# A change to a kernel

A Trainium2 kernel in raw Bass. Each change is traced through the code before it is run; then its result is given, and at the end why.

## The inputs

From the reference program:

~~~python
kernel_name = 'mk_conv_seq_d2_conv_nchw512_r2_0c22c0'
~~~

The reference program's inputs, by name, type and shape:

~~~text
x: float32 [4, 256, 32, 32]
L0_conv_Wb: float32 [256, 256]
L0_conv_Wc: float32 [256, 256]
L0_conv_Wd: float32 [256, 256]
L0_conv_gamma: float32 [1]
L1_conv_gamma: float32 [256]
L1_conv_beta: float32 [256]
L1_conv_wq: float32 [256, 256]
L1_conv_bq: float32 [256]
L1_conv_wk: float32 [256, 256]
L1_conv_bk: float32 [256]
L1_conv_wv: float32 [256, 256]
L1_conv_bv: float32 [256]
L1_conv_wp: float32 [256, 256]
L1_conv_bp: float32 [256]
~~~

## The kernel

This version passes the check below. Parts that the changes do not touch are left out, as marked.

~~~python
from contextlib import ExitStack
import concourse.bass as bass
from concourse import mybir
F32 = mybir.dt.float32
F32R = mybir.dt.float32r
ALU = mybir.AluOpType
ACT = mybir.ActivationFunctionType
AX_X = mybir.AxisListType.X
P = 128
IMAGES = 4
C = 256
KT = C // P
N = 1024
H = 512
NT = N // P
HEADS = 4
HD = C // HEADS
PAIRS = HEADS // 2
GROUP = C // 32
EPS = 1e-5
QSCALE = HD ** -0.5
T0_IMAGE = NT
T1_IMAGE = HEADS * NT
T1_BASE = IMAGES * T0_IMAGE
LAG = 2
FIRST_A = ["a0", "a1", "a2", "a3"]
D_STEPS = [1, 2, 4, 5]
TAIL0 = ["av0", "t6", ("av1", 0, 2), "t7", ("av1", 1, 2), "av2", "next_a0", ("av3", 0, 3), "next_a1",
         ("av3", 1, 3), "next_a2", ("av3", 2, 3), "next_a3"]
TAIL0_LAST = ["av0", "t6", "next_qk0", ("av1", 0, 2), "t7", ("av1", 1, 2), "next_qk1", ("av2", 0, 2),
              "next_qk2", ("av2", 1, 2), "next_qk3", ("av3", 0, 2), "next_qk4", ("av3", 1, 2),
              "s0", "next_qk5", "s1"]
TILES0 = ("t6", "t7", "s0", "s1")
def ends(parts):
    return [g if isinstance(g, str) else g[0] for g in parts if isinstance(g, str) or g[1] == g[2] - 1]
D_GROUPS = ["d0", "d1", "d2", "d3"]
PARTS0 = D_GROUPS + [g for g in TAIL0 if g not in TILES0]
PARTS0_LAST = ["gn0", "gn1"] + D_GROUPS + [g for g in TAIL0_LAST if g not in TILES0]
LAYER0 = ends(PARTS0)
STEPS1 = {
    0: ["first_qk6"], 1: ["qk7"], 2: ["v0"], 3: ["v1"], 5: ["v2"], 6: ["v3"],
    7: ["prev_out2"], 9: [("prev_out3", 0, 3)], 10: [("prev_out3", 1, 3)],
    11: [("prev_out3", 2, 3)], 13: ["first_gn0"], 15: ["first_gn1"],
    21: ["next_qk0"], 22: ["out0"], 23: ["next_qk1"], 25: ["next_qk2"], 26: ["next_qk3"],
    27: ["out1"], 29: ["next_qk4"], 30: ["next_qk5"], 31: ["next_qk6"],
}
AV_PARTS = 4
for step in range(T1_IMAGE):
    head_half = (step // AV_PARTS - 1) % 8
    av = ("prev_" if step < AV_PARTS else "") + f"av{head_half}"
    STEPS1.setdefault(step, []).append((av, step % AV_PARTS, AV_PARTS))
PARTS1 = [g for step in range(T1_IMAGE) for g in STEPS1[step]]
LAYER1 = ends(PARTS1)
PAIR_ENDS = ["prev_av7", "av1", "av3", "av5"]
SUM_BEHIND, PAIR_BEHIND = 1, 2
STEP_EPILOGUE = [("prev_out2", 0, 2), "prev_av7", ("prev_out2", 1, 2), "prev_out3"]
NORM_STEPS0 = [3, 4, 5, 6]
NORM_STEPS1 = [7, 10, 14, 17]
X_HALVES = 2
def of_image(parts, first=False, last=False):
    def has(name):
        return not ((first and name.startswith("prev_")) or (last and name.startswith("next_"))
                    or (not first and name.startswith("first_")))
    return [g for g in parts if has(g if isinstance(g, str) else g[0])]
STRETCHES = {"first_a": (FIRST_A, 1), "layer0": (PARTS0, IMAGES - 1), "layer0_last": (PARTS0_LAST, 1),
             "layer1_first": (of_image(PARTS1, first=True), 1), "layer1": (of_image(PARTS1), IMAGES - 2),
             "layer1_last": (of_image(PARTS1, last=True), 1), "epilogue": (STEP_EPILOGUE, 1)}
def place_groups():
    last_in = {0: 0, 1: 1}
    places, bases, base = {}, {}, KT
    for stretch, (parts, times) in STRETCHES.items():
        names = ends(parts)
        for _ in range(times):
            running, place = {}, {}
            for g in parts:
                name, part, of = (g, 0, 1) if isinstance(g, str) else g
                if part == 0:
                    bank = min((b for b in last_in if b not in running.values()), key=last_in.get)
                    running[name], place[name] = bank, (bank, last_in[bank] - base)
                if part == of - 1:
                    last_in[running.pop(name)] = base + names.index(name)
            assert places.setdefault(stretch, place) == place
            bases.setdefault(stretch, base)
            base += len(names)
    return places, bases
PLACES, BASES = place_groups()
class Plan:
    def __init__(self, stretch, repeat=0):
        self.names = ends(STRETCHES[stretch][0])
        self.places = PLACES[stretch]
        self.base = BASES[stretch] + len(self.names) * repeat
        self.first, self.last = stretch == "layer1_first", stretch == "layer1_last"
    def has(self, name):
        return name in self.names
    def number(self, name):
        return self.base + self.names.index(name)
    def bank(self, name):
        return self.places[name][0]
    def before(self, name):
        return self.base + self.places[name][1]
    def until(self, name, kinds):
        return sum(n.removeprefix("prev_").removeprefix("next_").removeprefix("first_").startswith(kinds)
                   for n in self.names[:self.names.index(name) + 1])
def plan0(i, last=False):
    return Plan("layer0_last") if last else Plan("layer0", i)
def plan1(i):
    if isinstance(i, int) and i == 0:
        return Plan("layer1_first")
    if isinstance(i, int) and i == IMAGES - 1:
        return Plan("layer1_last")
    return Plan("layer1", i - 1)
EXP_CREDIT = 2
TRANS_CREDIT = 4
SPLIT_CREDIT = 2
GROUP_CREDIT = 6
EVAC_CREDIT = 2
FREE_CREDIT = 1
BQ, BK, BV, BP, GNW, GNB, GAMMA = 0, 2, 4, 6, 8, 10, 12
NVEC = 13
GN_SETS = [(0, IMAGES - 1), (IMAGES - 1, IMAGES)]
WEIGHTS = ["b", "c", "d", "q", "k", "v", "p"]
LATER_WEIGHTS = WEIGHTS[2:]
def products(his, los):
    (ah, bh), (al, bl) = his, los
    return [(ah, bh), (al, bh), (ah, bl)]
def build(nc, x, weights, vecs, out):
    y_dram = nc.dram_tensor("y_scratch", (IMAGES, KT, P, N), F32, kind="Internal").ap()
    ctx = ExitStack()
    with ctx:
        def sb(name, shape, dt=F32, scope=ctx):
            return scope.enter_context(nc.sbuf_tensor(name, shape, dt))
        def sem(name):
            return ctx.enter_context(nc.semaphore(name))
# ... lines 134 to 148 left out
        rowsum = sb("rowsum", [P, 2])
        rsum = sb("rsum", [P, 2])
        w_hi = {w: sb(f"w{w}_hi", [P, KT, C], F32R) for w in "dqkvp"}
        w_lo = {w: sb(f"w{w}_lo", [P, KT, C], F32R) for w in "dqkvp"}
# ... lines 153 to 162 left out
        pt_lo = sb("pt_lo", [P, 2, NT, H], F32R)
        prob = sb("prob", [P, 2, N])
        h_hi = sb("h_hi", [P, KT, N], F32R)
        h_lo = sb("h_lo", [P, KT, N], F32R)
# ... lines 167 to 181 left out
        k_st = sb("k_st", [P, 2, HEADS, N], F32R)
        qk = sb("qk", [P, 2, 2, H], F32R)
        v_st = sb("v_st", [P, NT, HEADS, 2, HD], F32R)
        o_sum = sb("o_sum", [P, 2, H])
        o_hi = sb("o_hi", [P, KT, H], F32R)
        o_lo = sb("o_lo", [P, KT, H], F32R)
        y_res = sb("y_res", [P, 2, H])
        scores = ctx.enter_context(nc.psum_tensor("scores", [P, 2, N], F32))
        trans = ctx.enter_context(nc.psum_tensor("trans", [P, 2, H], F32))
        acc = ctx.enter_context(nc.psum_tensor("acc", [P, 2, H], F32))
        consts_ready = sem("consts_ready")
        vec_loaded = sem("vec_loaded")
        w_loaded = sem("w_loaded")
        later_loaded = sem("later_loaded")
        w_high = sem("w_high")
        w_split = sem("w_split")
        x_loaded = [sem("x_loaded0"), sem("x_loaded1")]
        x_high = sem("x_high")
        x_split = sem("x_split")
        res_loaded = sem("res_loaded")
        y_ready = sem("y_ready")
        y_stored = sem("y_stored")
        scores_ready = sem("scores_ready")
        max_ready = sem("max_ready")
        exp_ready = sem("exp_ready")
        rsum_ready = sem("rsum_ready")
        prob_ready = sem("prob_ready")
        transposed = sem("transposed")
        pt_high = sem("pt_high")
        pt_split = sem("pt_split")
        acc_done = sem("acc_done")
        acc_high = sem("acc_high")
        acc_evac = sem("acc_evac")
        gn_chain = sem("gn_chain")
        gn_var_ready = sem("gn_var_ready")
        gn_root_ready = sem("gn_root_ready")
        gn_stats = sem("gn_stats")
        gn_dev_ready = sem("gn_dev_ready")
        gn_affine = sem("gn_affine")
        y_loaded = sem("y_loaded")
        h_full = sem("h_full")
        h_high = sem("h_high")
        h_split = sem("h_split")
        qk_stacked = [sem("qk_stacked0"), sem("qk_stacked1")]
        o_part = sem("o_part")
        o_high = sem("o_high")
        o_split = sem("o_split")
        yres_loaded = sem("yres_loaded")
        out_stored = sem("out_stored")
        pool_steps = sem("pool_steps")
        plan_first_a, plan_epilogue = Plan("first_a"), Plan("epilogue")
        CHUNK_DMA = 4 * 16
        QK_IMAGE = 4 * CHUNK_DMA
        def head_outputs(step):
            return [name for name in ends(step) if "av" in name]
        def other_groups(step):
            return [name for name in ends(step) if "av" not in name]
        def h_difference(engine, c):
            k, half = c // 2, c % 2
            cols = slice(half * H, (half + 1) * H)
            engine.tensor_tensor(h_lo[:, k, cols], y_in[:, k, half, :], h_hi[:, k, cols].bitcast(F32),
                                 ALU.subtract).then_inc(h_split, 1)
        def pair_difference(engine, pair):
            engine.tensor_tensor(o_lo[:, pair, :], o_sum[:, pair, :], o_hi[:, pair, :].bitcast(F32),
                                 ALU.subtract).then_inc(o_split, 1)
        def flat(ap):
            return ap.rearrange("p a b -> p (a b)")
        def pt_block(buf, half_slot, t, h):
            return buf[:, half_slot, 4 * h:4 * h + 4, (t % 4) * P:(t % 4 + 1) * P]
        def d_part(buf, n):
            return buf[:, 2 * n:2 * n + 2, :].rearrange("p a b -> p (a b)")
        def qk_bias(r):
            return vec[:, BK + r // 4:BK + r // 4 + 1] if r % 4 >= 2 else bq8[:, r // 4:r // 4 + 1]
        block = ctx.enter_context(nc.Block())
        @block.sync
# ... lines 257 to 261 left out
            def load_x(i):
                for half in range(X_HALVES):
                    cols = slice(half * H, (half + 1) * H)
                    sp.dma_start(x_raw[:, :, cols], x[i, :, :, cols].rearrange("k p n -> p k n")).then_inc(x_loaded[half], 16)
# ... lines 266 to 269 left out
            def evacuated(plan, name):
                sp.wait_ge(acc_evac, EVAC_CREDIT + plan.number(name) + 1)
# ... lines 272 to 284 left out
            def load_y(i):
                sp.dma_start(y_in[:, :, :, :], y_dram[i].rearrange("k p (a n) -> p k a n", a=2)).then_inc(y_loaded, 16)
# ... lines 287 to 307 left out
            def load_residual(i, half):
                sp.wait_ge(out_stored, FREE_CREDIT + 64 * i + 32 * half)
                for o in range(2):
                    sp.dma_start(y_res[:, o, :], y_dram[i, o, :, half * H:(half + 1) * H]).then_inc(yres_loaded, 16)
            def store(plan, name, i):
                n = int(name[-1])
                evacuated(plan, name)
                sp.dma_start(out[i, n % 2, :, (n // 2) * H:(n // 2 + 1) * H], y_res[:, n % 2, :]).then_inc(out_stored, 16)
            def image1(i):
                plan = plan1(i)
                if plan.first:
                    restack(plan, "first_qk6")
                    sp.wait_ge(y_stored, FREE_CREDIT + IMAGES * 64)
                restack(plan, "qk7")
                if not plan.last:
                    sp.wait_ge(h_split, 4 * i + 4)
                    load_y(i + 1)
                if not plan.first:
                    store(plan, "prev_out2", i - 1)
                    store(plan, "prev_out3", i - 1)
                load_residual(i, 0)
                for name in plan.names:
                    if name.startswith("next_qk"):
                        restack(plan, name)
                    elif name.startswith("out"):
                        store(plan, name, i)
                load_residual(i, 1)
# ... lines 335 to 342 left out
        def _(pool):
# ... lines 344 to 356 left out
            def wait_scalar(semaphore, value):
                pool.wait_ge(semaphore, value)
                pool.sem_inc(pool_steps, 1)
            def normalise(t0, t):
                wait_scalar(rsum_ready, t0 + t + 1)
                p = prob[:, t % 2, :]
                nc.gpsimd.tensor_scalar(p, p, rsum[:, t % 2:t % 2 + 1], 1.0, ALU.mult, ALU.mult)\
                    .then_inc(prob_ready, 1)
            def norm_chunk(n, c):
                k, half = c // 2, c % 2
                if c == 0:
                    wait_scalar(y_loaded, 16 * n + 16)
                    wait_scalar(gn_affine, n + 1)
                y = y_in[:, k, half, :]
                nc.gpsimd.tensor_scalar(y, y, gn_now[:, k:k + 1], gn_now[:, KT + k:KT + k + 1],
                                        ALU.mult, ALU.add).then_inc(h_full, 1)
            def norm_chunk_low(n, c):
                pool.wait_ge(h_high, 4 * n + c + 1)
                h_difference(nc.gpsimd, c)
            def norm_root(n):
                images = slice(*GN_SETS[n])
                pool.wait_ge(gn_var_ready, n + 1)
                nc.gpsimd.tensor_tensor(gn_root[:, images, :], gn_var[:, images, :], minus_half[:, images, :],
                                        ALU.pow).then_inc(gn_root_ready, 1)
            def norm_step(n, s):
                if s - 2 in NORM_STEPS1:
                    norm_chunk_low(n, NORM_STEPS1.index(s - 2))
                if s in NORM_STEPS1:
                    norm_chunk(n, NORM_STEPS1.index(s))
            with pool.Fori(0, IMAGES - 1) as i:
                for t in range(T0_IMAGE):
                    normalise(T0_IMAGE * i, t)
            for t in range(T0_IMAGE):
                if t == 2:
                    norm_root(0)
                normalise(T0_IMAGE * (IMAGES - 1), t)
                if t in NORM_STEPS0:
                    norm_chunk(0, NORM_STEPS0.index(t))
            normalise(T1_BASE, 0)
            def pair_low(i, j):
                pool.wait_ge(o_high, 4 * i + j // 2 + 1)
                pair_difference(nc.gpsimd, (j // 2) % 2)
            def pairs_of(i, names):
                for name in names:
                    if name in PAIR_ENDS:
                        pair_low(i - 1 if name == "prev_av7" else i, int(name[-1]))
            def image1(i):
                plan = plan1(i)
                for s in range(T1_IMAGE):
                    if s + 1 < T1_IMAGE or not plan.last:
                        normalise(T1_BASE + T1_IMAGE * i, s + 1)
                    if plan.first and s == 17:
                        norm_root(1)
                    if not plan.last:
                        norm_step(i + 1, s)
                    if s >= PAIR_BEHIND:
                        pairs_of(i, [name for name in head_outputs(STEPS1[s - PAIR_BEHIND]) if plan.has(name)])
            image1(0)
            with pool.Fori(1, IMAGES - 1) as i:
                image1(i)
            image1(IMAGES - 1)
        @block.scalar
        def _(act):
            act.sem_inc(exp_ready, EXP_CREDIT)
            def wait_acc(number):
                act.wait_ge(acc_done, GROUP_CREDIT + number + 1)
            def exp(t0, t):
                act.wait_ge(max_ready, t0 + t + 1)
                act.wait_ge(transposed, TRANS_CREDIT + 2 * (t0 + t) - 2)
                nc.scalar.activation(prob[:, t % 2, :], scores[:, t % 2, :], ACT.Exp,
                                     bias=negmax[:, t % 2:t % 2 + 1], scale=1.0,
                                     accum_out=rowsum[:, t % 2:t % 2 + 1]).then_inc(exp_ready, 1)
            def trans_high(t0, t, av_before):
                if t % 4 == 0 and av_before is not None:
                    wait_acc(av_before)
                for h in range(2):
                    act.wait_ge(transposed, TRANS_CREDIT + 2 * (t0 + t) + h + 1)
                    nc.scalar.activation(pt_block(pt_hi, (t // 4) % 2, t, h),
                                         trans[:, h, :].rearrange("p (j n) -> p j n", n=P),
                                         ACT.Copy).then_inc(pt_high, 1)
            def weight_high(w):
                nc.scalar.activation(flat(w_hi[w]), flat(w_raw[w]), ACT.Copy,
                                     scale=QSCALE if w == "q" else 1.0).then_inc(w_high, 1)
            def x_part_high(i, half):
                act.wait_ge(x_loaded[half], 16 * i + 16)
                cols = slice(half * H, (half + 1) * H)
                nc.scalar.activation(x_hi[:, :, cols], x_raw[:, :, cols], ACT.Copy).then_inc(x_high, 1)
            def high(dst, plan, name):
                wait_acc(plan.number(name))
                nc.scalar.activation(dst, acc[:, plan.bank(name), :], ACT.Copy).then_inc(acc_high, 1)
            def a_high(plan, name):
                a = int(name[-1])
                high(a_hi[:, a % 2, (a // 2) * H:(a // 2 + 1) * H], plan, name)
# ... lines 450 to 462 left out
            def chunk_high(plan, name, i):
                r = int(name[-1])
                act.wait_ge(qk_stacked[r % 2], FREE_CREDIT + QK_IMAGE * i + CHUNK_DMA * (r // 2))
                wait_acc(plan.number(name))
                nc.scalar.activation(qk[:, r % 2, 0, :], acc[:, plan.bank(name), :], ACT.Identity,
                                     bias=qk_bias(r), scale=1.0).then_inc(acc_high, 1)
            def norm_chunk_high(n, c):
                k, half = c // 2, c % 2
                act.wait_ge(h_full, 4 * n + c + 1)
                nc.scalar.activation(h_hi[:, k, half * H:(half + 1) * H], y_in[:, k, half, :], ACT.Copy)\
                    .then_inc(h_high, 1)
            def image0(i, last):
                plan, t0 = plan0(i, last), T0_IMAGE * i
                def trans(t):
                    before = BASES["layer0"] + len(LAYER0) * (i - 1) + LAYER0.index("av3" if t >= 4 else "av1")
                    trans_high(t0, t, before)
# ... lines 479 to 503 left out
            def values_high(plan, name):
                v = int(name[-1])
                wait_acc(plan.number(name))
                for j in range(2):
                    ins = nc.scalar.activation(
                        v_st[:, 2 * v + j, :, 0, :],
                        acc[:, plan.bank(name), j * C:(j + 1) * C].rearrange("p (h d) -> p h d", d=HD), ACT.Copy)
                ins.then_inc(acc_high, 1)
            def output_rows(plan, name, i):
                j = int(name[-1])
                pair = (j // 2) % 2
                rows = slice((j % 2) * HD, (j % 2 + 1) * HD)
                wait_acc(plan.number(name))
                if j % 2 == 0:
                    act.wait_ge(o_split, FREE_CREDIT + 4 * i + max(j // 2 - 1, 0))
                nc.scalar.activation(o_sum[rows, pair, :], acc[HD:2 * HD, plan.bank(name), :], ACT.Identity,
                                     bias=vec[rows, BV + pair:BV + pair + 1], scale=1.0).then_inc(o_part, 1)
            def pair_high(plan, name, i):
                pair = (int(name[-1]) // 2) % 2
                act.wait_ge(acc_evac, EVAC_CREDIT + plan.number(name) + 1)
                nc.scalar.activation(o_hi[:, pair, :], o_sum[:, pair, :], ACT.Copy).then_inc(o_high, 1)
            def pairs_of(plan, step, i):
                for name in ends(step):
                    if plan.has(name) and name in PAIR_ENDS:
                        pair_high(plan, name, i - 1 if name == "prev_av7" else i)
            def evacuate(plan, names, i):
                for name in names:
                    if not plan.has(name):
                        continue
                    if name.startswith("next_qk"):
                        chunk_high(plan, name, i + 1)
                    elif name.startswith(("qk", "first_qk")):
                        chunk_high(plan, name, i)
                    elif name.startswith("v"):
                        values_high(plan, name)
                    elif name == "prev_av7":
                        output_rows(plan, name, i - 1)
                    elif name.startswith("av"):
                        output_rows(plan, name, i)
            exp(T1_BASE, 1)
            def image1(i):
                plan, t1 = plan1(i), T1_BASE + T1_IMAGE * i
                for s in range(T1_IMAGE):
                    j = s // 4
                    if j >= 2:
                        before = plan.number(f"av{j - 2}")
                    elif plan.first:
                        before = None
                    elif j == 1:
                        before = plan.number("prev_av7")
                    else:
                        before = plan.base - (LAYER1[::-1].index("av6") + 1)
                    if s >= SUM_BEHIND:
                        evacuate(plan, head_outputs(STEPS1[s - SUM_BEHIND]), i)
                    if s >= PAIR_BEHIND:
                        pairs_of(plan, STEPS1[s - PAIR_BEHIND], i)
                    trans_high(t1, s, before)
                    if s + LAG < T1_IMAGE or not plan.last:
                        exp(t1, s + LAG)
                    if not plan.last and s - 1 in NORM_STEPS1:
                        norm_chunk_high(i + 1, NORM_STEPS1.index(s - 1))
                    evacuate(plan, other_groups(STEPS1[s]), i)
                evacuate(plan, head_outputs(STEPS1[T1_IMAGE - 1]), i)
            image1(0)
            with act.Fori(1, IMAGES - 1) as i:
                image1(i)
            image1(IMAGES - 1)
            evacuate(plan_epilogue, ends(STEP_EPILOGUE), IMAGES)
            pairs_of(plan_epilogue, STEP_EPILOGUE, IMAGES)
        @block.vector
        def _(dve):
            dve.sem_inc(acc_evac, EVAC_CREDIT)
            dve.sem_inc(pt_split, SPLIT_CREDIT)
            def row_max(t0, t):
                dve.wait_ge(scores_ready, t0 + t + 1)
                nc.vector.tensor_reduce(negmax[:, t % 2:t % 2 + 1], scores[:, t % 2, :], AX_X, ALU.max,
                                        negate=True).then_inc(max_ready, 1)
            def recip(t0, t):
                dve.wait_ge(exp_ready, EXP_CREDIT + t0 + t + 1)
                nc.vector.reciprocal(rsum[:, t % 2:t % 2 + 1], rowsum[:, t % 2:t % 2 + 1]).then_inc(rsum_ready, 1)
            def trans_low(t0, t):
                for h in range(2):
                    dve.wait_ge(pt_high, 2 * (t0 + t) + h + 1)
                    slot = (t // 4) % 2
                    nc.vector.tensor_tensor(pt_block(pt_lo, slot, t, h),
                                            trans[:, h, :].rearrange("p (j n) -> p j n", n=P),
                                            pt_block(pt_hi, slot, t, h).bitcast(F32),
                                            ALU.subtract).then_inc(pt_split, 1)
            def wait_acc(number):
                dve.wait_ge(acc_done, GROUP_CREDIT + number + 1)
            links = [0]
            def link(instructions):
                for ins in instructions:
                    ins.then_inc(gn_chain, 1)
                links[0] += len(instructions)
                dve.wait_ge(gn_chain, links[0])
            def norm_channels(n):
                first, end = GN_SETS[n]
                for m in range(KT * first, KT * end):
                    nc.vector.bn_aggr(gn_mv[:, m // KT, m % KT, :], y_stats[:, m * 12:(m + 1) * 12])\
                        .then_inc(gn_stats, 1)
            def norm_deviations(n, plan, name="gn0"):
                images = slice(*GN_SETS[n])
                size = GN_SETS[n][1] - GN_SETS[n][0]
                avg = acc[:, plan.bank(name), 0:size * KT * 2].rearrange("p (i k v) -> p i k v", k=KT, v=2)
                wait_acc(plan.number(name))
                nc.vector.tensor_copy(gn_mean[:, images, :], avg[:, :, :, 0]).then_inc(gn_chain, 1)
                links[0] += 1
                nc.vector.tensor_copy(gn_var[:, images, :], avg[:, :, :, 1]).then_inc(acc_evac, 1)
                dve.wait_ge(gn_chain, links[0])
                link([nc.vector.tensor_tensor(gn_dev[:, images, :], gn_mv[:, images, :, 0], gn_mean[:, images, :],
                                              ALU.subtract)])
                nc.vector.tensor_tensor(gn_sqdev[:, images, :], gn_dev[:, images, :], gn_dev[:, images, :],
                                        ALU.mult).then_inc(gn_dev_ready, 1)
            def norm_variance(n, plan, name="gn1"):
                images = slice(*GN_SETS[n])
                size = GN_SETS[n][1] - GN_SETS[n][0]
                dev = acc[:, plan.bank(name), 0:size * KT].rearrange("p (i k) -> p i k", k=KT)
                wait_acc(plan.number(name))
                dve.wait_ge(acc_evac, EVAC_CREDIT + plan.number(name.replace("1", "0")) + 1)
                nc.vector.scalar_tensor_tensor(gn_var[:, images, :], dev, EPS, gn_var[:, images, :],
                                               ALU.add, ALU.add).then_inc(acc_evac, 1)
                dve.wait_ge(acc_evac, EVAC_CREDIT + plan.number(name) + 1)
                dve.sem_inc(gn_var_ready, 1)
            def norm_affine(n):
                first, end = GN_SETS[n]
                dve.wait_ge(gn_root_ready, n + 1)
                images = range(first, end)
                link([nc.vector.tensor_tensor(gn_scale[:, m, 0:KT], gn_root[:, m, :], vec[:, GNW:GNW + KT],
                                              ALU.mult) for m in images])
                link([nc.vector.tensor_tensor(gn_scale[:, m, KT:2 * KT], gn_mean[:, m, :],
                                              gn_scale[:, m, 0:KT], ALU.mult) for m in images])
                link([nc.vector.tensor_tensor(gn_scale[:, m, KT:2 * KT], vec[:, GNB:GNB + KT],
                                              gn_scale[:, m, KT:2 * KT], ALU.subtract) for m in images])
            def norm_low(c):
                dve.wait_ge(h_high, c + 1)
                h_difference(nc.vector, c)
            def norm_next(m):
                nc.vector.tensor_copy(gn_now[:, :], gn_scale[:, m, :]).then_inc(gn_affine, 1)
            def weight_low(w):
                dve.wait_ge(w_high, WEIGHTS.index(w) + 1)
                nc.vector.scalar_tensor_tensor(flat(w_lo[w]), flat(w_raw[w]), QSCALE if w == "q" else 1.0,
                                               flat(w_hi[w]).bitcast(F32), ALU.mult, ALU.subtract).then_inc(w_split, 1)
            def x_part_low(i, half):
                dve.wait_ge(x_high, X_HALVES * i + half + 1)
                cols = slice(half * H, (half + 1) * H)
                nc.vector.tensor_tensor(x_lo[:, :, cols], x_raw[:, :, cols], x_hi[:, :, cols].bitcast(F32),
                                        ALU.subtract).then_inc(x_split, 1)
            def low(lo, hi, plan, name, highs):
                dve.wait_ge(acc_high, highs)
                nc.vector.tensor_tensor(lo, acc[:, plan.bank(name), :], hi.bitcast(F32),
                                        ALU.subtract).then_inc(acc_evac, 1)
            def a_low(plan, name, highs):
                a = int(name[-1])
                cols = slice((a // 2) * H, (a // 2 + 1) * H)
                low(a_lo[:, a % 2, cols], a_hi[:, a % 2, cols], plan, name, highs)
# ... lines 660 to 671 left out
            dve.wait_ge(vec_loaded, 16)
            nc.vector.tensor_scalar(bq8[:, :], vec[:, BQ:BQ + 2], QSCALE, None, ALU.mult).then_inc(w_split, 1)
            HIGH0 = KT + len(FIRST_A)
            KINDS0, KINDS1 = ("d", "a0", "a1", "a2", "a3", "qk"), ("v", "qk")
            HIGH_IMAGE0 = plan0(0).until(LAYER0[-1], KINDS0)
            HIGH_LAYER0 = HIGH0 + HIGH_IMAGE0 * (IMAGES - 1) + plan0(IMAGES - 1, True).until("next_qk5", KINDS0)
            HIGH_IMAGE1 = plan1(1).until(plan1(1).names[-1], KINDS1)
            def chunk_low(plan, name, highs):
                r = int(name[-1])
                dve.wait_ge(acc_high, highs)
                nc.vector.scalar_tensor_tensor(qk[:, r % 2, 1, :], acc[:, plan.bank(name), :], qk_bias(r),
                                               qk[:, r % 2, 0, :].bitcast(F32),
                                               ALU.add, ALU.subtract).then_inc(acc_evac, 1)
            def image0(i, last):
                plan, t0 = plan0(i, last), T0_IMAGE * i
                highs = HIGH0 + HIGH_IMAGE0 * i
                def result(a):
                    if a == 0:
                        dve.wait_ge(res_loaded, 64 * i + 64)
                    wait_acc(plan.number(f"av{a}"))
                    nc.vector.scalar_tensor_tensor(y_out[:, a, :], acc[:, plan.bank(f"av{a}"), :],
                                                   vec[:, GAMMA:GAMMA + 1], y_out[:, a, :],
                                                   ALU.mult, ALU.add).then_inc(acc_evac, 1)
                    dve.wait_ge(acc_evac, EVAC_CREDIT + plan.number(f"av{a}") + 1)
                    col = ((i * KT + a % 2) * 2 + a // 2) * 6
                    nc.vector.bn_stats(y_stats[:, bass.ds(col, 6)], y_out[:, a, :]).then_inc(y_ready, 1)
                if last:
                    dve.wait_ge(y_ready, 4 * (IMAGES - 1))
# ... lines 700 to 721 left out
                for name in ends(TAIL0_LAST if last else TAIL0):
# ... lines 723 to 727 left out
                    elif name.startswith("t"):
                        trans_low(t0, n)
                        if name == "t7" and not last:
                            for half in range(X_HALVES):
                                x_part_low(i + 1, half)
                    elif name.startswith("av"):
                        result(n)
                    elif name.startswith("next_a"):
                        a_low(plan, name, highs + plan.until(name, KINDS0))
                    else:
                        chunk_low(plan, name, highs + plan.until(name, KINDS0))
            with dve.Fori(0, IMAGES - 1) as i:
                image0(i, False)
            image0(IMAGES - 1, True)
            dve.wait_ge(y_ready, 4 * IMAGES)
            norm_channels(1)
            def values_low(plan, name, highs):
                v = int(name[-1])
                dve.wait_ge(acc_high, highs)
                for j in range(2):
                    ins = nc.vector.tensor_tensor(
                        v_st[:, 2 * v + j, :, 1, :],
                        acc[:, plan.bank(name), j * C:(j + 1) * C].rearrange("p (h d) -> p h d", d=HD),
                        v_st[:, 2 * v + j, :, 0, :].bitcast(F32), ALU.subtract)
                ins.then_inc(acc_evac, 1)
            def output_add(plan, name, i):
                j = int(name[-1])
                pair = (j // 2) % 2
                rows = slice((j % 2) * HD, (j % 2 + 1) * HD)
                dve.wait_ge(o_part, 8 * i + j + 1)
                nc.vector.tensor_tensor(o_sum[rows, pair, :], acc[0:HD, plan.bank(name), :],
                                        o_sum[rows, pair, :], ALU.add).then_inc(acc_evac, 1)
            def result(plan, name, i):
                n = int(name[-1])
                o = n % 2
                wait_acc(plan.number(name))
                dve.wait_ge(yres_loaded, 64 * i + 32 * (n // 2) + 32)
                nc.vector.scalar_tensor_tensor(y_res[:, o, :], acc[:, plan.bank(name), :],
                                               vec[:, BP + o:BP + o + 1], y_res[:, o, :],
                                               ALU.add, ALU.add).then_inc(acc_evac, 1)
            def evacuate(plan, names, i, highs_before):
                for name in names:
                    if not plan.has(name):
                        continue
                    highs = highs_before + plan.until(name, KINDS1)
                    if name == "first_gn0":
                        norm_deviations(1, plan, name)
                    elif name == "first_gn1":
                        norm_variance(1, plan, name)
                    elif "qk" in name:
                        chunk_low(plan, name, highs)
                    elif name.startswith("v"):
                        values_low(plan, name, highs)
                    elif name == "prev_av7":
                        output_add(plan, name, i - 1)
                    elif name.startswith("av"):
                        output_add(plan, name, i)
                    elif name.startswith("prev_out"):
                        result(plan, name, i - 1)
                    else:
                        result(plan, name, i)
            def image1(i):
                plan, t1 = plan1(i), T1_BASE + T1_IMAGE * i
                highs = HIGH_LAYER0 + (0 if plan.first else 1 + HIGH_IMAGE1 * i)
                for s in range(T1_IMAGE):
                    if s + 1 < T1_IMAGE or not plan.last:
                        recip(t1, s + 1)
                    if s >= SUM_BEHIND:
                        evacuate(plan, other_groups(STEPS1[s - SUM_BEHIND]), i, highs)
                    if s + LAG < T1_IMAGE or not plan.last:
                        row_max(t1, s + LAG)
                    trans_low(t1, s)
                    if s >= SUM_BEHIND:
                        evacuate(plan, head_outputs(STEPS1[s - SUM_BEHIND]), i, highs)
                    if s == 1 and not plan.last:
                        dve.wait_ge(h_split, 4 * i + 4)
                        norm_next(i + 1)
                    if s == 18 and plan.first:
                        norm_affine(1)
                evacuate(plan, ends(STEPS1[T1_IMAGE - 1]), i, highs)
            image1(0)
            with dve.Fori(1, IMAGES - 1) as i:
                image1(i)
            image1(IMAGES - 1)
            output_add(plan_epilogue, "prev_av7", IMAGES - 1)
            dve.wait_ge(o_high, 4 * IMAGES)
            pair_difference(nc.vector, 1)
            evacuate(plan_epilogue, ["prev_out2", "prev_out3"], IMAGES, 0)
        @block.tensor
        def _(pe):
            pe.sem_inc(transposed, TRANS_CREDIT)
            pe.sem_inc(acc_done, GROUP_CREDIT)
            def run(dst, pairs, starts=True, stops=True):
                for n, (w, m) in enumerate(pairs):
                    ins = nc.tensor.matmul(dst, w, m, start=(starts and n == 0),
                                           stop=(stops and n == len(pairs) - 1))
                return ins
            def bank_free(plan, name):
                pe.wait_ge(acc_evac, EVAC_CREDIT + plan.before(name) + 1)
            def group(plan, name, pairs, cols=slice(0, H), part=0, parts=1):
                if part == 0:
                    bank_free(plan, name)
                size = len(pairs) // parts
                ins = run(acc[:, plan.bank(name), cols], pairs[part * size:(part + 1) * size],
                          part == 0, part == parts - 1)
                if part == parts - 1:
                    ins.then_inc(acc_done, 1)
            def evacuated(number):
                pe.wait_ge(acc_evac, EVAC_CREDIT + number + 1)
            def over_k(w, m):
                return [pair for k in range(KT)
                        for pair in products((w(0, k), m(0, k)), (w(1, k), m(1, k)))]
            def transpose_tile(t0, t):
                pe.wait_ge(prob_ready, t0 + t + 1)
                for h in range(2):
                    pe.wait_ge(pt_split, 2 * (t0 + t) + h + 1)
                    for b in range(4):
                        j = 4 * h + b
                        ins = nc.tensor.transpose(trans[:, h, b * P:(b + 1) * P],
                                                  prob[:, t % 2, j * P:(j + 1) * P], ident[:, :])
                    ins.then_inc(transposed, 1)
            w = lambda name: (lambda part, k, cols: (w_hi, w_lo)[part][name][:, k, cols])
            wb, wc, wd, wq, wk, wv, wp = (w(n) for n in "bcdqkvp")
            abc = lambda part, k, cols: (wk_hi, wk_lo)[part][:, k, cols]
            col = lambda n, size: slice(n * size, (n + 1) * size)
            pe.wait_ge(w_split, 2)
            for ct in range(KT):
                run(acc[:, ct, 0:C], over_k(lambda part, k: wb(part, k, col(ct, P)),
                                            lambda part, k: wc(part, k, slice(0, C)))).then_inc(acc_done, 1)
            pe.wait_ge(consts_ready, 6)
            evacuated(1)
            def a_group(plan, name):
                a = int(name[-1])
                group(plan, name, over_k(lambda part, k: abc(part, k, col(a % 2, P)),
                                         lambda part, k: (x_hi, x_lo)[part][:, k, col(a // 2, H)]))
            for n, name in enumerate(FIRST_A):
                if n % 2 == 0:
                    pe.wait_ge(x_split, n // 2 + 1)
                a_group(plan_first_a, name)
            h_part = lambda part, k, cols: (h_hi, h_lo)[part][:, k, cols]
            def chunk(plan, name, part=0, parts=1):
                r = int(name[-1])
                wt = wk if r % 4 >= 2 else wq
                group(plan, name, over_k(lambda part, k: wt(part, k, col(r // 4, P)),
                                         lambda part, k: h_part(part, k, col(r % 2, H))),
                      part=part, parts=parts)
            def norm_group(plan, name, n, src, width):
                first, end = GN_SETS[n]
                rhs = src[:, first:end].rearrange("p i k v -> p (i k v)" if width == 2 else "p i k -> p (i k)")
                group(plan, name, [(gavg[:, :], rhs)], slice(0, (end - first) * KT * width))
            def two_tiles(plan, name, n, source, weight):
                bank_free(plan, name)
                for j in range(2):
                    ins = run(acc[:, plan.bank(name), col(j, C)],
                              over_k(lambda part, k: source(part, k, col(2 * n + j, P)),
                                     lambda part, k: weight(part, k, slice(0, C))))
                ins.then_inc(acc_done, 1)
            def scores1(i, t1, s):
                head, tile = (s // 4) % 4, 4 * (s // 16) + s % 4
                if s in (0, 8):
                    for slot in range(2):
                        pe.wait_ge(qk_stacked[slot], FREE_CREDIT + QK_IMAGE * i + CHUNK_DMA * (2 if s == 0 else 4))
                pe.wait_ge(exp_ready, t1 + s + 1)
                for mh in range(2):
                    ins = run(scores[:, s % 2, col(mh, H)],
                              [(q_st[:, head, col(tile, P)], k_st[:, part, head, col(mh, H)]) for part in range(2)])
                ins.then_inc(scores_ready, 1)
            def image0(i, last):
                plan, t0 = plan0(i, last), T0_IMAGE * i
                def scores0(s):
                    pe.wait_ge(exp_ready, t0 + s + 1)
                    for mh in range(2):
                        ins = run(scores[:, s % 2, col(mh, H)],
                                  over_k(lambda part, k: (a_hi, a_lo)[part][:, k, col(s, P)],
                                         lambda part, k: (x_hi, x_lo)[part][:, k, col(mh, H)]))
                    ins.then_inc(scores_ready, 1)
                def values(n, part, parts):
                    half, ct = n // 2, n % 2
                    if ct == 0 and part == 0:
                        pe.wait_ge(pt_split, SPLIT_CREDIT + 2 * t0 + 8 * (half + 1))
                    group(plan, f"av{n}", [
                        pair for j in range(NT)
                        for pair in products((d_hi[:, j, col(ct, P)], pt_hi[:, half, j, :]),
                                             (d_lo[:, j, col(ct, P)], pt_lo[:, half, j, :]))],
                        part=part, parts=parts)
                def project_d(n):
                    if n == 0:
                        pe.wait_ge(w_split, len(WEIGHTS) + 1)
                    two_tiles(plan, f"d{n}", n, lambda part, k, cols: (x_hi, x_lo)[part][:, k, cols], wd)
                for s in range(T0_IMAGE):
# ... lines 918 to 922 left out
                    if last and s == 0:
                        pe.wait_ge(gn_stats, KT * GN_SETS[0][1])
                        norm_group(plan, "gn0", 0, gn_mv, 2)
                    if last and s == 1:
                        pe.wait_ge(gn_dev_ready, 1)
                        norm_group(plan, "gn1", 0, gn_sqdev, 1)
                    if s >= LAG:
# ... lines 930 to 933 left out
                for g in TAIL0_LAST if last else TAIL0:
# ... lines 935 to 938 left out
                    elif name.startswith("t"):
                        transpose_tile(t0, n)
                    elif name.startswith("av"):
                        values(n, part, parts)
                    elif name.startswith("next_a"):
                        if n == 0:
                            pe.wait_ge(x_split, X_HALVES * (i + 2))
                        a_group(plan, name)
                    else:
                        if n == 0:
                            pe.wait_ge(h_split, 4)
                        chunk(plan, name)
            with pe.Fori(0, IMAGES - 1) as i:
                image0(i, False)
            image0(IMAGES - 1, True)
            def project_v(plan, name):
                two_tiles(plan, name, int(name[-1]), h_part, wv)
            def values(plan, name, part, parts, t1):
                j = int(name[-1])
                if part == 0:
                    pe.wait_ge(pt_split, SPLIT_CREDIT + 2 * t1 + 8 * (j + 1))
                if name == "av0":
                    evacuated(plan.number(f"v{part}"))
                group(plan, name, [(v_st[:, b, j % 4, :, :].rearrange("p v d -> p (v d)"), src[:, j % 2, b, :])
                                   for b in range(NT) for src in (pt_hi, pt_lo)], part=part, parts=parts)
            def project_out(plan, name, i, part, parts):
                n = int(name[-1])
                if n % 2 == 0:
                    pe.wait_ge(o_split, FREE_CREDIT + 4 * i + n + (1 if part + 1 < parts else 2))
                group(plan, name, over_k(lambda part, k: wp(part, k, col(n % 2, P)),
                                         lambda part, k: (o_hi, o_lo)[part][:, k, :]), part=part, parts=parts)
            def run_groups(plan, step, i, t1):
                for g in step:
                    name, part, parts = g if not isinstance(g, str) else (g, 0, 1)
                    if not plan.has(name):
                        continue
                    if name == "next_qk0":
                        pe.wait_ge(h_split, 4 * i + 8)
                    if name == "first_gn0":
                        pe.wait_ge(gn_stats, KT * IMAGES)
                        norm_group(plan, name, 1, gn_mv, 2)
                    elif name == "first_gn1":
                        pe.wait_ge(gn_dev_ready, 2)
                        norm_group(plan, name, 1, gn_sqdev, 1)
                    elif "qk" in name:
                        chunk(plan, name, part, parts)
                    elif name == "prev_av7":
                        values(plan, name, part, parts, t1 - T1_IMAGE)
                    elif name.startswith("av"):
                        values(plan, name, part, parts, t1)
                    elif name.startswith("v"):
                        project_v(plan, name)
                    elif name.startswith("prev_out"):
                        project_out(plan, name, i - 1, part, parts)
                    else:
                        project_out(plan, name, i, part, parts)
            def image1(i):
                plan, t1 = plan1(i), T1_BASE + T1_IMAGE * i
                for s in range(T1_IMAGE):
                    if plan.first and s == 0:
                        run_groups(plan, STEPS1[s], i, t1)
                    if s + LAG < T1_IMAGE:
                        scores1(i, t1, s + LAG)
                    elif not plan.last:
                        scores1(i + 1, t1 + T1_IMAGE, s + LAG - T1_IMAGE)
                    if plan.last and s == T1_IMAGE - 1:
                        run_groups(plan, STEPS1[s], i, t1)
                    transpose_tile(t1, s)
                    if not (plan.first and s == 0) and not (plan.last and s == T1_IMAGE - 1):
                        run_groups(plan, STEPS1[s], i, t1)
            image1(0)
            with pe.Fori(1, IMAGES - 1) as i:
                image1(i)
            image1(IMAGES - 1)
            run_groups(plan_epilogue, STEP_EPILOGUE, IMAGES, T1_BASE + T1_IMAGE * IMAGES)
_IN = {"x": "x", "b": "L0_conv_Wb", "c": "L0_conv_Wc", "d": "L0_conv_Wd", "q": "L1_conv_wq",
       "k": "L1_conv_wk", "v": "L1_conv_wv", "p": "L1_conv_wp"}
def kernel(**inputs):
    import numpy as np
    import concourse.bacc as bacc
    from concourse.bass_utils import run_bass_kernel_spmd
    x = np.ascontiguousarray(inputs["x"])
    arrays = {
        "in_x": x.reshape(IMAGES, KT, P, N),
    }
    for w in "bc":
        arrays[f"in_w{w}"] = np.ascontiguousarray(inputs[_IN[w]])
    arrays["in_wlater"] = np.ascontiguousarray(
        np.stack([np.asarray(inputs[_IN[w]]).T for w in LATER_WEIGHTS]).reshape(-1, P, C))
    columns = [np.asarray(inputs[n]).reshape(KT, P).T for n in (
        "L1_conv_bq", "L1_conv_bk", "L1_conv_bv", "L1_conv_bp", "L1_conv_gamma", "L1_conv_beta")]
    columns.append(np.broadcast_to(np.asarray(inputs["L0_conv_gamma"]).reshape(1, 1), (P, 1)))
    arrays["in_vecs"] = np.ascontiguousarray(np.concatenate(columns, axis=1))
    nc = bacc.Bacc("TRN2", target_bir_lowering=False, num_devices=1)
    t = {n: nc.dram_tensor(n, a.shape, F32, kind="ExternalInput").ap() for n, a in arrays.items()}
    out = nc.dram_tensor("out_0", (IMAGES, KT, P, N), F32, kind="ExternalOutput").ap()
# ... lines 1035 to 1038 left out
~~~

## The check

Each version is built for the chip and then run in the instruction-level simulator with its race detector on. The run must end, and the outputs must be finite and agree with the reference within bounds. A version can fail by a data race, a semaphore race, a deadlock, NaN or inf, wrong values, a read of memory that it has not written, or a refusal by the build. The simulator fills memory that was never written with NaN and refuses most reads of bytes that still belong to an earlier tile. The race detector takes semaphore waits and drains, with what follows from them, as order. Queue order serves between TensorE's matmuls and transposes, except in the row-tile case below; on another engine it does not order a compute instruction's write after an earlier compute instruction's read, whatever the distance. It also counts as data races, when nothing orders them, two engines on one PSUM bank and 32-partition quadrant, reads included; two matmuls from different row tiles of one tiling mode into one bank and quadrant; and two Pool instructions in which different Q7 cores both read or both write the same 16 partitions, the cores being counted from each operand's start partition. A wait on an engine's compute instruction covers its earlier compute instructions. Most reads of SBUF or PSUM bytes last written under another tensor's name are refused, padding included.

## Change 1, to the kernel above

~~~diff
--- before.py
+++ after.py
@@ -53,6 +53,7 @@
 LAYER1 = ends(PARTS1)
 PAIR_ENDS = ["prev_av7", "av1", "av3", "av5"]
 SUM_BEHIND, PAIR_BEHIND = 1, 2
+DVE_TILES = 2
 STEP_EPILOGUE = [("prev_out2", 0, 2), "prev_av7", ("prev_out2", 1, 2), "prev_out3"]
 NORM_STEPS0 = [3, 4, 5, 6]
 NORM_STEPS1 = [7, 10, 14, 17]
@@ -206,6 +207,7 @@
         exp_ready = sem("exp_ready")
         rsum_ready = sem("rsum_ready")
         prob_ready = sem("prob_ready")
+        last_prob_ready = sem("last_prob_ready")
         transposed = sem("transposed")
         pt_high = sem("pt_high")
         pt_split = sem("pt_split")
@@ -403,7 +405,7 @@
             def image1(i):
                 plan = plan1(i)
                 for s in range(T1_IMAGE):
-                    if s + 1 < T1_IMAGE or not plan.last:
+                    if s + 1 < T1_IMAGE - DVE_TILES or not plan.last:
                         normalise(T1_BASE + T1_IMAGE * i, s + 1)
                     if plan.first and s == 17:
                         norm_root(1)
@@ -581,6 +583,11 @@
             def recip(t0, t):
                 dve.wait_ge(exp_ready, EXP_CREDIT + t0 + t + 1)
                 nc.vector.reciprocal(rsum[:, t % 2:t % 2 + 1], rowsum[:, t % 2:t % 2 + 1]).then_inc(rsum_ready, 1)
+            def normalise_last(t0, t):
+                dve.wait_ge(rsum_ready, t0 + t + 1)
+                p = prob[:, t % 2, :]
+                nc.vector.tensor_scalar(p, p, rsum[:, t % 2:t % 2 + 1], 1.0, ALU.mult, ALU.mult)\
+                    .then_inc(last_prob_ready, 1)
             def trans_low(t0, t):
                 for h in range(2):
                     dve.wait_ge(pt_high, 2 * (t0 + t) + h + 1)
@@ -792,10 +799,15 @@
                 for s in range(T1_IMAGE):
                     if s + 1 < T1_IMAGE or not plan.last:
                         recip(t1, s + 1)
-                    if s >= SUM_BEHIND:
+                        if plan.last and s + 1 >= T1_IMAGE - DVE_TILES:
+                            normalise_last(t1, s + 1)
+                    late = plan.first and s < AV_PARTS
+                    if s >= SUM_BEHIND and not late:
                         evacuate(plan, other_groups(STEPS1[s - SUM_BEHIND]), i, highs)
                     if s + LAG < T1_IMAGE or not plan.last:
                         row_max(t1, s + LAG)
+                    if s >= SUM_BEHIND and late:
+                        evacuate(plan, other_groups(STEPS1[s - SUM_BEHIND]), i, highs)
                     trans_low(t1, s)
                     if s >= SUM_BEHIND:
                         evacuate(plan, head_outputs(STEPS1[s - SUM_BEHIND]), i, highs)
@@ -837,8 +849,11 @@
             def over_k(w, m):
                 return [pair for k in range(KT)
                         for pair in products((w(0, k), m(0, k)), (w(1, k), m(1, k)))]
-            def transpose_tile(t0, t):
-                pe.wait_ge(prob_ready, t0 + t + 1)
+            def transpose_tile(t0, t, last=False):
+                if last and t >= T1_IMAGE - DVE_TILES:
+                    pe.wait_ge(last_prob_ready, t - (T1_IMAGE - DVE_TILES) + 1)
+                else:
+                    pe.wait_ge(prob_ready, t0 + t + 1)
                 for h in range(2):
                     pe.wait_ge(pt_split, 2 * (t0 + t) + h + 1)
                     for b in range(4):
@@ -1003,7 +1018,7 @@
                         scores1(i + 1, t1 + T1_IMAGE, s + LAG - T1_IMAGE)
                     if plan.last and s == T1_IMAGE - 1:
                         run_groups(plan, STEPS1[s], i, t1)
-                    transpose_tile(t1, s)
+                    transpose_tile(t1, s, plan.last)
                     if not (plan.first and s == 0) and not (plan.last and s == T1_IMAGE - 1):
                         run_groups(plan, STEPS1[s], i, t1)
             image1(0)
~~~

### Trace

1. Hunks in order.
- `DVE_TILES = 2`: a constant, for tiles 30 and 31 of the last image.
- `last_prob_ready`: a new semaphore.
- Pool `image1`: in the last image `normalise` stops at tile 29.
- `normalise_last` on Vector: in place on `prob[:, t % 2, :]`, scalar `rsum[:, t % 2]`, increments `last_prob_ready`.
- Vector `image1`: calls it after `recip`; in the first image for s < 4 it moves `other_groups` evacuation behind `row_max` (`acc`, `qk`, `v_st`, `scores`, `negmax`).
- `transpose_tile` gets `last` and waits on `last_prob_ready` for t >= 30; its call in `image1` passes `plan.last`.

2. Are the tiles covered exactly once? Pool in the last image runs `s + 1 < 30`, so s = 0..28 give tiles 1..29. Tile 0 comes from the previous image's s = 31. Vector has `s + 1 >= 30` inside `s + 1 < 32`, so s = 29 and 30 give tiles 30 and 31. For images 0..2 `not plan.last` keeps Pool on all tiles, and `plan.last` is a Python flag, so the Fori body builds consistently. Tensor waits `t - 30 + 1`, that is 1 and 2, against two increments. Only Vector increments that semaphore, so no other increment can meet the waits. `image0` calls use `last=False`.

3. Is the new operand legal and its data written? `tensor_scalar` fp32 SBUF to SBUF with a [P, 1] pointer and an immediate is an ordinary Vector form; one tensor input, so the two-input quadrant hang cannot begin there. `prob` is written by `exp(t)`. The chain is `exp_ready` into `recip`, then `rsum_ready`. The Trainium skill's Vector page warns that a [P, 1] result used at once as a scalar on the same engine reads stale without a semaphore. `dve.wait_ge(rsum_ready, t0 + t + 1)` is that wait, and `recip` alone increments it in printed code, once per tile, so for tile 30 the value can be reached only by `recip(30)`. Closed.

4. Slot reuse: does `recip(30)` overwrite `rsum[:, 0]` while Pool's tile 28 reads it? `recip(30)` waits for `exp(30)`, which waits `transposed >= 4 + 2*(t0+30) - 2`, meaning tile 28 transposed; that transpose waited for Pool's `prob_ready` of 28. Tile 31 follows tile 29 in the same way. The same chain orders `exp(31)` writing `prob[:, 1]` after Pool's and Tensor's accesses of tile 29. No exp or recip of tile 32 exists in the last image, so no later writer follows `normalise_last`.

5. What order went with the removed Pool increments? Previously `normalise(31)` on Pool followed `pair_low` of `av5` (s = 29, since av5 ends at step 27), so Tensor's wait at tile 31 covered it, and through transposes so did Scalar and Vector. Now the last `prob_ready` is tile 29 at s = 28, before that `pair_low`.

The suspicion: Pool's fifteenth `o_split` increment and the epilogue's sixteenth, made by Vector through `pair_difference(nc.vector, 1)`, could be unordered, so that Tensor's wait for 15 is met by 14 Pool increments and Vector's one. `STEP_EPILOGUE` begins with `("prev_out2", 0, 2)`, whose wait is `FREE_CREDIT + 4*3 + 2 + 1`, that is 15 above the credit. Only after it does Tensor issue `prev_av7`. Vector's increment waits `o_high >= 16`; the sixteenth `pair_high` waits for `acc_evac` of `prev_av7`, hence `output_add`, `o_part` and `acc_done` of `prev_av7`. Vector's increment therefore lies after the wait for 15, which only Pool can meet. Part 1 waits for 16, all of them. That closes it.

6. Other uses of the same Pool result. `pair_low(av5)` writes `o_lo[:, 0, :]`, read by Tensor after the wait for 15. Earlier readers are out0 and out1; out1 stands in step 27 before av5's last part, so av5's `acc_done` covers it and `o_high >= 15` descends from that. Scalar's `output_rows` for av6 waits 12 + 2 = 14, Pool's av3 pair, already past. av6 and av7 write pair 1, not the pair-0 rows that Pool still reads. `pool_steps` loses two increments; no printed line waits on it.

7. First-image reorder, s = 1. Vector runs `recip(2)`, `row_max(3)`, evacuation of `first_qk6`, `trans_low(1)`. Does `row_max(3)` need that evacuation? It needs Tensor's `scores1(3)` at s = 1, issued before `qk7`, after `first_qk6`, `scores1(2)` and `transpose_tile(0)`. It waits for `exp(1)`, issued before Scalar's loop. No dependence on the moved evacuation.

8. s = 2: `row_max(4)` needs `scores1(4)`, behind `transpose_tile(1)` and `qk7`. Tile 1's transpose needs `pt_split` through tile 0 (credit 2), which Vector did at s = 0. Banks: at the end of layer0_last next_qk4 ends before av3, next_qk5 takes next_qk4's bank, first_qk6 takes av3's, and qk7 takes next_qk5's. So qk7 needs next_qk5's evacuation, made in the tail loop. `exp(2)` is at Scalar s = 0. `recip(3)` needs `exp(3)`, at Scalar s = 1 ahead of qk7's `chunk_high`. Scalar's earlier `first_qk6` copy waits for chunk 4 to be restacked; restack is partly left out, but chunk 4's evacuation precedes.

9. s = 3: `row_max(5)` needs `scores1(5)`, behind `v0`, which needs first_qk6's bank, evacuated at Vector's s = 1, and behind `transpose_tile(2)`, which needs `trans_low(1)`. `recip(4)` needs `exp(4)` at Scalar s = 2, after qk7's copy, which waits for chunk 5 restacked. All precede. At s = 4 the old order returns: v1's evacuation needs Scalar s = 3; `exp(5)` there needs `row_max(5)`, already issued. s = 0 has no evacuation. There is no cycle.

10. Do counts or hazards move? The order of evacuations among themselves is unchanged, so `acc_evac` numbers and `highs` still match. `acc` bank use stays Scalar, `acc_high`, Vector, `acc_evac`, Tensor. `row_max(3)` overwrites `negmax[:, 1]` only after `scores_ready`, which follows `exp(1)`. Delayed `qk` and `v_st` writes stay after their `acc_high` waits, and their readers wait for `acc_evac`. Closed there.

11. Last trips on Vector: s = 29 runs `recip(30)`, `normalise_last(30)`, `row_max(31)`; s = 30 needs `exp(31)`, which needs tile 29 transposed, from Pool's last normalise. Tensor's tile 30 then waits for 1 and tile 31 for 2; the step-31 groups of the last image precede tile 31's transpose and need no tile-31 data. Progress holds.

12. Forecast: no fault was found. The riskiest new access is `normalise_last` reading the fresh `rsum`, closed by its `rsum_ready` wait; the riskiest lost order is `o_split`, closed by Tensor's wait for 15 before `prev_av7`. The version should pass, with some uncertainty for the parts left out.

Verdict before the run: it passes the check (chance of passing: 88 in 100).

### Result

The version passed the check.

## Why change 1 passed

A near version failed with a semaphore race:

~~~text
SemaphoreRace: DVE (I-4251) increments semaphore 117:prob_ready from 158 to 159 and is not ordered after PE (I-7874)'s wait for it >= 158, which can be met by Pool (I-922) (incremented it to 158) and also by this update: on hardware the wait may pass after either.
~~~

From that version to this one:

~~~diff
--- before.py
+++ after.py
@@ -208,4 +208,5 @@
         rsum_ready = sem("rsum_ready")
         prob_ready = sem("prob_ready")
+        last_prob_ready = sem("last_prob_ready")
         transposed = sem("transposed")
         pt_high = sem("pt_high")
@@ -587,5 +588,5 @@
                 p = prob[:, t % 2, :]
                 nc.vector.tensor_scalar(p, p, rsum[:, t % 2:t % 2 + 1], 1.0, ALU.mult, ALU.mult)\
-                    .then_inc(prob_ready, 1)
+                    .then_inc(last_prob_ready, 1)
             def trans_low(t0, t):
                 for h in range(2):
@@ -849,6 +850,9 @@
                 return [pair for k in range(KT)
                         for pair in products((w(0, k), m(0, k)), (w(1, k), m(1, k)))]
-            def transpose_tile(t0, t):
-                pe.wait_ge(prob_ready, t0 + t + 1)
+            def transpose_tile(t0, t, last=False):
+                if last and t >= T1_IMAGE - DVE_TILES:
+                    pe.wait_ge(last_prob_ready, t - (T1_IMAGE - DVE_TILES) + 1)
+                else:
+                    pe.wait_ge(prob_ready, t0 + t + 1)
                 for h in range(2):
                     pe.wait_ge(pt_split, 2 * (t0 + t) + h + 1)
@@ -1015,5 +1019,5 @@
                     if plan.last and s == T1_IMAGE - 1:
                         run_groups(plan, STEPS1[s], i, t1)
-                    transpose_tile(t1, s)
+                    transpose_tile(t1, s, plan.last)
                     if not (plan.first and s == 0) and not (plan.last and s == T1_IMAGE - 1):
                         run_groups(plan, STEPS1[s], i, t1)
~~~

Two engines now normalise the last image's probability tiles: Pool through tile 29, Vector tiles 30 and 31. The easiest thing to break was the count that Tensor waits on. For tile 29 the wait is `t0 + t + 1` = 128 + 29 + 1 = 158.

Vector's tile 30 runs after `recip(30)`, which follows `exp(30)`. That `exp` waits for `transposed` at 4 + 2 * 158 - 2 = 318, which means tile 28 is transposed. Nothing there orders it after Pool's tile 29 or after Tensor's wait for 158.

The near version incremented `prob_ready` from `normalise_last`. The message says so: the DVE update from 158 to 159 "is not ordered after" PE's wait for 158, which Pool's increment or this one can meet. The rule, taken from the message, is that a wait must not be satisfiable by one increment and also, in its place, by another that is ordered neither after the wait nor after the increments that it counts. On that count Tensor could pass before Pool had scaled tile 29 (not run).

Here `.then_inc(last_prob_ready, 1)` gives Vector its own semaphore, and `pe.wait_ge(last_prob_ready, t - (T1_IMAGE - DVE_TILES) + 1)` waits for 1 and 2, Vector's only two increments. In the printed code `prob_ready` is left to Pool alone.

Within Vector, `dve.wait_ge(rsum_ready, t0 + t + 1)` protects the fresh scalar; the Vector engine page says a same-engine read of it without a wait can be stale.

The trace in hindsight. The forecast was right. Step 2 decided it: only Vector increments the new semaphore, with waits 1 and 2 against two increments. Step 5 closed the similar risk on `o_split`: Pool makes 3 + 4 + 4 + 4 = 15 increments, and Vector's sixteenth follows Tensor's wait for 15. Step 2 on the `image0` calls and step 8 on `restack` rest partly on left-out lines. The pass settles in the simulator the doubts about the first-image reorder and the dropped Pool increments; it says nothing about the chip.

To carry over. When part of a loop's work moves to another engine, check whether its increments land on a semaphore whose earlier waits the old engine was meant to meet; unless the new increment is ordered after those waits, or after the increments that they count, it can meet them too.
